# A change to a kernel

A Trainium2 kernel in raw Bass. Each change is traced through the code before it is run; then its result is given, and at the end why.

## The kernel

This version passes the check below. Parts that the changes do not touch are left out, as marked.

~~~python
from contextlib import ExitStack
import concourse.bass as bass
from concourse import mybir
ALU = mybir.AluOpType
ACT = mybir.ActivationFunctionType
AX = mybir.AxisListType
F32 = mybir.dt.float32
F16 = mybir.dt.float16
I32 = mybir.dt.int32
P = 128
HI, LO = 0, 1
PASSES = ((HI, HI), (LO, HI), (HI, LO))
SWB = 64.0
SH0 = SWB
SX = 8.0
SW = 64.0
SWC = 32.0
SH1 = SX * SWC
SA = 512.0
LORA_SCALE = 2.0
EPS_TOPK = 1e-6
FAR = 1e30
def build_program(nc, cond_gt, cond_er, xT, x, wc, mask, bias0, router, w0, wbase, bias1, lora_a, lora_b,
                  gate, w1, out):
    _, KT, N = xT.shape
    D = KT * P
    B = cond_er.shape[1]
    GH, TQ = wc.shape[1:3]
    Q = P // TQ
    E = gate.shape[2]
    S = N // B
    NT = N // P
    TPB = S // P
    PAIRS = E // 2
    PW = 2 * D
    NEXP, WE = w1.shape[1:]
    FT = 3
    F = (WE - FT * D) // (2 * KT)
    FS = [min(P, F - P * f) for f in range(FT)]
    SHARED = NEXP - E
    FLAT = NEXP * WE
    NP = NT
    PIECE = FLAT // NP
    K_TOP = 2
    TILES = (N * K_TOP + E * (P - 1)) // P
    PAD = E // 2
    LOOPS = (TILES - 5) // 2
    TWO = NT // 2
    SF = SHARED * F
    REST = SF % P
    ST = SF // P + 1
    SR = [P] * (ST - 1) + [REST]
    EARLY = 3 * ST
    DOWN = {ST + 1: 0, EARLY - 1: 1, EARLY + 1: 2}
    WARM = 14
    SCALED = {EARLY + 1: (0, 1), EARLY + 3: (2,), B * ST - 1: (3,)}
    ROW = 2 * D + 2
    w1_flat = w1.rearrange("p e w -> p (e w)")
    slot_rows = nc.dram_tensor("slot_rows", (TILES * P, ROW), F16).ap()
    results = nc.dram_tensor("results", (P + K_TOP * N, D), F32).ap()
    with ExitStack() as ctx:
        def sb(name, shape, dt, where=ctx):
            return where.enter_context(nc.sbuf_tensor(name, shape, dt))
        def sem(name):
            return ctx.enter_context(nc.semaphore(name))
        def flat(ap):
            return ap.rearrange("p a b -> p (a b)")
        xrow = sb("xrow", [P, NT, ROW], F16)
        hs = sb("hs", [P, 2, KT, N], F16)
        x1 = sb("x1", [P, NT, D], F32)
        w1s = sb("w1s", [P, 2, FLAT], F16)
        wls = sb("wls", [P, B, 2, KT, D], F16)
        rs = sb("rs", [P, 2, 2, KT, E], F16)
# ... lines 74 to 81 left out
        ident16 = sb("ident16", [P, P], F16)
        before = sb("before", [P, P], F16)
# ... lines 84 to 100 left out
        idx = sb("idx", [P, 2, NT], I32)
        tef = sb("tef", [1, TILES], F32)
        te = sb("te", [1, TILES], I32)
        te4 = sb("te4", [1, LOOPS, 4], I32)
        exp_warm = sb("exp_warm", [1, 1], F32)
        warm = sb("warm", [P, 512], F16)
        xs = xrow[:, :, 0:2 * D].rearrange("p t (a k n) -> p t a k n", a=2, k=KT)
        place = xrow[:, :, 2 * D:ROW].bitcast(I32)
        l0 = ExitStack()
        w0s = sb("w0s", [P, 2, KT, E * D], F16, l0)
        first = ExitStack()
        mask_in = sb("mask_in", [P, KT * D], F32, first)
        wacc = sb("wacc", [P, B, KT * D], F32, first)
        first.close()
        second = ExitStack()
        piece = sb("piece", [P, 2, PIECE], F32, second)
        la = sb("la", [P, D], F32, second)
        lb = sb("lb", [P, D], F32, second)
        lbw = sb("lbw", [P, 2, D], F32, second)
        wb_in = sb("wb_in", [P, KT * D], F32, second)
        wl = sb("wl", [P, 2, KT * D], F32, second)
        second.close()
        l0.close()
        sil = sb("sil", [P, 2, S], F32)
        prod = sb("prod", [P, 2, S], F32)
        rows = sb("rows", [P, 2, ROW], F16)
        rT = sb("rT", [P, 2, 2, KT, P], F16)
        ract = sb("ract", [P, 2, 2, F], F16)
        aT = sb("aT", [P, 2, FT, 2, P], F16)
        yb = sb("yb", [P, 2, D], F32)
        yg0 = sb("yg0", [P, K_TOP, TPB, D], F32)
        acts = sb("acts", [P, 2, ST, 2, S], F16)
        ids = sb("ids", [P, 2], I32)
        wc_in = x1[:].rearrange("p a b -> p (a b)").rearrange("p (h q w) -> p h q w", h=GH, q=TQ)
        w0_in = [w1s[:, hl, FLAT - (n + 1) * 2 * KT * PW:FLAT - n * 2 * KT * PW].bitcast(F32)
                 .rearrange("p (k w) -> p k w", k=KT) for hl in range(2) for n in range(2)]
        x_in = [w1s[:, hl, FLAT - 4 * KT * PW - (n + 1) * 2 * KT * S:FLAT - 4 * KT * PW - n * 2 * KT * S].bitcast(F32)
                .rearrange("p (k w) -> p k w", k=KT) for hl in range(2) for n in range(2)]
        YW = 2 * K_TOP * TPB * D
        yg = [yg0[:]] + [w1s[:, HI, FLAT - (n + 1) * YW:FLAT - n * YW].bitcast(F32)
                         .rearrange("p (k t d) -> p k t d", k=K_TOP, t=TPB) for n in range(B - 1)]
        bank = [ctx.enter_context(nc.psum_tensor(f"bank{i}", [P, 512], F32)) for i in range(8)]
        bank16 = [b[:].bitcast(F16) for b in bank]
        names = (
            "s_y",
            "s_mask",
# ... lines 147 to 185 left out
            "s_rank",
            "s_idx",
            "s_scat",
            "s_gu",
            "s_sil",
            "s_prod",
            "s_ahi",
            "s_alo",
            "s_dn",
            "s_acc",
            "s_ra",
            "s_rx",
            "s_rg",
            "s_ru",
            "s_rsil",
            "s_rprod",
            "s_rhi",
            "s_rlo",
            "s_rc",
            "s_rcx",
            "s_rd",
            "s_ry",
            "s_w1",
            "s_scaled",
            "s_add1",
            "s_cmb",
            "s_out",
        )
        sm = {n: sem(n) for n in names}
        s_wc = [sem(f"s_wc{c}") for c in range(2 * GH)]
        s_x1 = [sem(f"s_x1{c}") for c in range(2)]
        s_xin = [sem(f"s_xin{c}") for c in range(B)]
        s_w0in = [sem(f"s_w0in{c}") for c in range(PAIRS)]
        s_piece = [sem(f"s_piece{c}") for c in range(NP)]
        s_row = [sem(f"s_row{c}") for c in range(2)]
        s_ids = [sem(f"s_ids{c}") for c in range(2)]
        s_put = [sem(f"s_put{c}") for c in range(2)]
        s_yg = [sem(f"s_yg{c}") for c in range(B)]
        SMALL = 16 * 5
        PARTS = [slice(0, TPB), slice(TPB, 2 * TPB), slice(2 * TPB, NT)]
        ALL = slice(0, NT)
        block = ctx.enter_context(nc.Block())
        def w_gu(hl, k, g, f):
            full = SF - REST
            o = k * 2 * SF + (g * full + f * P if f < ST - 1 else 2 * full)
            return w1s[:, hl, o:o + (P if f < ST - 1 else 2 * REST)]
        def w_dn(hl, f):
            o = KT * 2 * SF + f * D
            return w1s[0:SR[f], hl, o:o + D]
        def chunk(c, hl):
            return xs[:, c * TPB:(c + 1) * TPB, hl].rearrange("p t k n -> p k t n")
        def side(i):
            return (i + i // EARLY) % 2
        def h_bank(i):
            return bank[(i + 4) % 6 if i < B * KT else 4 + i % 2]
        def turned():
            return bank[6][:, 0:2 * D].rearrange("p (t k n) -> p t k n", t=2, k=KT)
        def known(i):
            return not isinstance(i, int) or 0 <= i < TILES
        def again(i):
            return not isinstance(i, int) or i >= 2
        def landed(i, par):
            return i * 8 + (16 - 8 * par)
        def run_tiles(eng, step, ahead):
            for s in range(-2, 3):
                step(s, s % 2)
            pairs = (TILES - 3 - ahead) // 2
            with eng.Fori(0, pairs) as j:
                step(j * 2 + 3, 1)
                step(j * 2 + 4, 0)
            for s in range(3 + 2 * pairs, TILES + 1):
                step(s, s % 2)
        @block.sync
        def _(sp):
# ... lines 260 to 265 left out
            def load_x(c):
                sp.dma_start(x_in[c], xT[:, :, c * S:(c + 1) * S]).then_inc(s_xin[c], 16)
            def load_w0(j):
                sp.dma_start(w0_in[j], w0[:, :, j * PW:(j + 1) * PW]).then_inc(s_w0in[j], 16)
# ... lines 270 to 284 left out
            for i in range(NP):
# ... lines 286 to 290 left out
                if i >= 2:
                    first, end = ((i + n - 2) * TILES // (NP - 2) for n in range(2))
                    sp.dma_start(slot_rows[first * P:end * P, :].rearrange("(i p) w -> p i w", p=P),
                                 zrow[:].unsqueeze(1).to_broadcast([P, end - first, ROW])).then_inc(sm["s_zero"], 16)
            def load(i, par):
                sp.dma_start(rows[:, par], slot_rows[bass.ds(i * P, P), :]).then_inc(s_row[par], 16)
            def step(s, par):
                if known(s + 4):
                    sp.wait_ge(sm["s_ra"], s + 3)
                    load(s + 4, par)
                if known(s):
                    if again(s):
                        sp.wait_ge(s_put[par], landed(s - 2, par))
                    sp.dma_start(ids[:, par:par + 1].bitcast(F16),
                                 slot_rows[bass.ds(s * P, P), 2 * D:ROW]).then_inc(s_ids[par], 16)
            sp.wait_ge(sm["s_scat"], 16 * K_TOP * NT)
            load(0, 0)
            load(1, 1)
            run_tiles(sp, step, 4)
            sp.wait_ge(s_put[0], 16 * ((TILES + 1) // 2))
            sp.wait_ge(s_put[1], 16 * (TILES // 2))
            for c in range(B):
                for k in range(K_TOP):
# ... lines 314 to 322 left out
        def _(pool):
            done = [0]
            def link(ins):
                done[0] += 1
                ins.then_inc(sm["s_pool"], 1)
                pool.wait_ge(sm["s_pool"], done[0])
            link(nc.gpsimd.memset(ident[:], 0.0))
            link(nc.gpsimd.affine_select(out=ident[:], in_=ident[:], compare_op=ALU.not_equal, fill=1.0, base=0,
# ... lines 331 to 344 left out
            for i in range(NP):
                pool.wait_ge(sm["s_pcsc"], i + 1)
                nc.gpsimd.tensor_tensor(w1s[:, LO, i * PIECE:(i + 1) * PIECE], piece[:, i % 2],
                                        w1s[:, HI, i * PIECE:(i + 1) * PIECE], ALU.subtract).then_inc(sm["s_pclo"], 1)
            pool.wait_ge(sm["s_zero"], 16 * (NP - 2))
            pool.wait_ge(sm["s_idx"], 1)
            for k in range(K_TOP):
# ... lines 352 to 354 left out
                for t in range(NT):
                    if not k:
                        pool.wait_ge(sm["s_rows"], t + 1)
                    pool.indirect_dma_start(slot_rows, bass.IndirectOffsetOnAxis(idx[:, k, t:t + 1], 0),
                                            xrow[:, t], None).then_inc(sm["s_scat"], 16)
            for i in range(TILES):
                q = i % 2
                if i >= 1:
                    pool.wait_ge(s_put[1 - q], landed(i - 1, 1 - q))
                pool.wait_ge(s_ids[q], landed(i, q))
                pool.wait_ge(sm["s_ry"], i + 1)
                pool.indirect_dma_start(results, bass.IndirectOffsetOnAxis(ids[:, q:q + 1], 0),
                                        yb[:, q], None).then_inc(s_put[q], 16)
            for t in range(NT):
                c, q = t // TPB, t % TPB
# ... lines 370 to 374 left out
        def _(act):
            def h_hi(layer, c):
                act.wait_ge(sm["s_bsc"], 1)
                for o in range(KT):
                    i = layer * B * KT + c * KT + o
                    act.wait_ge(sm["s_h"], i + 1)
                    nc.scalar.activation(hs[:, HI, o, c * S:(c + 1) * S], h_bank(i)[:], ACT.Identity,
                                         bias=b_sc[:, layer, o:o + 1]).then_inc(sm["s_hhi"], 1)
            def w0_hi(j):
                act.wait_ge(s_w0in[j], 16)
                nc.scalar.activation(w0s[:, HI, :, j * PW:(j + 1) * PW], w0_in[j], ACT.Copy,
                                     scale=SW).then_inc(sm["s_w0hi"], 1)
            act.dma_start(b_in[:, 0], bias0).then_inc(sm["s_small"], 16)
            act.dma_start(b_in[:, 1], bias1).then_inc(sm["s_small"], 16)
# ... lines 389 to 393 left out
            act.wait_ge(sm["s_small"], SMALL)
            nc.scalar.activation(rs[:, :, HI], rin[:], ACT.Copy, scale=SW).then_inc(sm["s_rsp"], 1)
            def exps(n, tiles, scale):
                act.wait_ge(sm["s_exq"], n + 1)
                nc.scalar.activation(ex[:, tiles], ex[:, tiles], ACT.Exp, scale=scale).then_inc(sm["s_exp"], 1)
# ... lines 399 to 408 left out
            def add_bias(t):
                nc.scalar.activation(x1[:, t], x1[:, t], ACT.Identity, bias=BIAS[:, t:t + 1]).then_inc(sm["s_bias"], 1)
            def tr_hi(m):
                act.wait_ge(sm["s_tr"], m + 1)
                nc.scalar.activation(xs[:, 2 * m:2 * m + 2, HI], turned(), ACT.Copy, scale=SX).then_inc(sm["s_trhi"], 1)
            def copy_rows(c, tiles=(0, TPB - 1)):
                for t in range(c * TPB + tiles[0], c * TPB + tiles[1] + 1):
                    act.wait_ge(sm["s_rt"], t + 1)
                    nc.scalar.activation(xrow[:, t, 0:2 * D], bank16[4 + t % 2][:, 0:2 * D],
                                         ACT.Copy).then_inc(sm["s_rows"], 1)
            def split_piece(i):
                act.wait_ge(s_piece[i], 16)
                nc.scalar.activation(w1s[:, HI, i * PIECE:(i + 1) * PIECE], piece[:, i % 2], ACT.Copy,
                                     scale=SW).then_inc(sm["s_pchi"], 1)
                act.wait_ge(sm["s_pchi"], i + 1)
                nc.scalar.activation(piece[:, i % 2], piece[:, i % 2], ACT.Copy, scale=SW).then_inc(sm["s_pcsc"], 1)
            def wl_hi(b):
                act.wait_ge(sm["s_wlf"], b + 1)
                nc.scalar.activation(flat(wls[:, b, HI]), wl[:, b % 2], ACT.Copy).then_inc(sm["s_wlhi"], 1)
            for m in range(TWO):
                if m == 1 or m == 2:
# ... lines 430 to 452 left out
            def shared_act(i):
                c, f, p = i // ST, i % ST, side(i)
                M = SR[f]
                gate = bank[2 * p][0:P] if f < ST - 1 else bank[2 * p][REST:2 * REST]
                if i == 0:
                    tr_hi(TWO - 1)
                act.wait_ge(sm["s_gu"], i + 1)
                if i >= 2:
                    act.wait_ge(sm["s_prod"], i - 1)
                nc.scalar.activation(sil[0:M, p], gate, ACT.Silu, scale=1.0 / (SH1 * SW)).then_inc(sm["s_sil"], 1)
                if i == 1:
                    h_hi(1, B - 1)
                if i == 3:
                    copy_rows(B - 1, (0, 1))
                if i == 4:
                    copy_rows(B - 1, (2, 3))
                act.wait_ge(sm["s_prod"], i + 1)
                if f == 0 and c >= 2:
                    act.wait_ge(sm["s_dn"], (c - 1) * TPB)
                nc.scalar.activation(acts[0:M, c % 2, f, HI], prod[0:M, p], ACT.Copy).then_inc(sm["s_ahi"], 1)
            for i in range(EARLY):
                shared_act(i)
                if i == ST + 1:
                    exps(3, ALL, 1.0 / (SH1 * SW))
            def step(s, par):
                i, q = s + 1, 1 - par
                if known(i):
                    act.wait_ge(sm["s_rg"], i + 1)
                    if again(i):
                        act.wait_ge(sm["s_rprod"], i - 1)
                    nc.scalar.activation(sil[:, q, 0:F], bank[2 * q][:, 0:F], ACT.Silu,
                                         scale=1.0 / (SH1 * SW)).then_inc(sm["s_rsil"], 1)
                    act.wait_ge(sm["s_rprod"], i + 1)
                    if again(i):
                        act.wait_ge(sm["s_rc"], i - 1)
                    nc.scalar.activation(ract[:, q, HI], prod[:, q, 0:F], ACT.Copy).then_inc(sm["s_rhi"], 1)
                i = s - 1
                if known(i):
                    act.wait_ge(sm["s_rd"], i + 1)
                    if again(i):
                        act.wait_ge(s_put[q], landed(i - 2, q))
                    nc.scalar.activation(yb[:, q], bank[6 + q][:, 0:D], ACT.Copy).then_inc(sm["s_ry"], 1)
            act.wait_ge(sm["s_prod"], EARLY)
            run_tiles(act, step, 1)
            act.wait_ge(sm["s_rprod"], TILES)
            for i in range(EARLY, B * ST):
                shared_act(i)
                for c in SCALED.get(i, ()):
                    act.wait_ge(s_yg[c], 16 * K_TOP)
                    act.wait_ge(sm["s_w1"], 1)
                    for t in range(c * TPB, (c + 1) * TPB):
                        y = yg[c][:, 0, t % TPB]
                        nc.scalar.activation(y, y, ACT.Copy, scale=W1[:, t:t + 1]).then_inc(sm["s_scaled"], 1)
        @block.vector
        def _(dve):
            done = [0]
            def link(ins):
                done[0] += 1
                ins.then_inc(sm["s_dve"], 1)
                dve.wait_ge(sm["s_dve"], done[0])
            def h_lo(layer, c):
                for o in range(KT):
                    i = layer * B * KT + c * KT + o
                    dve.wait_ge(sm["s_hhi"], i + 1)
                    nc.vector.scalar_tensor_tensor(hs[:, LO, o, c * S:(c + 1) * S], h_bank(i)[:],
                                                   b_sc[:, layer, o:o + 1], hs[:, HI, o, c * S:(c + 1) * S],
                                                   ALU.add, ALU.subtract).then_inc(sm["s_hlo"], 1)
            def masked(b):
                dve.wait_ge(sm["s_mixed"], b + 1)
                nc.vector.scalar_tensor_tensor(wacc[:, b], bank[b][:], SWB, mask_in[:], ALU.mult,
                                               ALU.mult).then_inc(sm["s_wacc"], 1)
            def w0_lo(j):
                dve.wait_ge(sm["s_w0hi"], j + 1)
                cols = slice(j * PW, (j + 1) * PW)
                nc.vector.scalar_tensor_tensor(w0s[:, LO, :, cols], w0_in[j], SW, w0s[:, HI, :, cols],
                                               ALU.mult, ALU.subtract).then_inc(sm["s_w0lo"], 1)
            nc.vector.memset(warm[:], 0.0).then_inc(sm["s_warm"], 1)
            dve.wait_ge(sm["s_pool"], 2)
# ... lines 531 to 538 left out
            nc.vector.tensor_scalar(b_sc[:, 0], b_in[:, 0], SH0, None, ALU.mult)
            nc.vector.tensor_scalar(b_sc[:, 1], b_in[:, 1], SH1, None, ALU.mult).then_inc(sm["s_bsc"], 1)
            masked(1)
            dve.wait_ge(sm["s_rsp"], 1)
            nc.vector.scalar_tensor_tensor(rs[:, :, LO].rearrange("p a k e -> p a (k e)"),
                                           rin[:].rearrange("p a k e -> p a (k e)"), SW,
                                           rs[:, :, HI].rearrange("p a k e -> p a (k e)"),
                                           ALU.mult, ALU.subtract).then_inc(sm["s_rsp"], 1)
            masked(2)
            masked(3)
            h_lo(0, 0)
            def each(a, tiles):
                return a[:, tiles].unsqueeze(2).to_broadcast([P, tiles.stop - tiles.start, E])
            def per_expert(a):
                return a.unsqueeze(1).to_broadcast([P, NT, E])
            def top(src, best, onehot, tiles):
                h = tiles.stop - tiles.start
                link(nc.vector.tensor_reduce(best[:, tiles], src, AX.X, ALU.max))
                link(nc.vector.tensor_tensor(t1[:, tiles], src, each(best, tiles), ALU.is_equal))
                link(nc.vector.tensor_tensor(t1[:, tiles], t1[:, tiles],
                                             rank_e[:].unsqueeze(1).to_broadcast([P, h, E]), ALU.mult))
                link(nc.vector.tensor_reduce(K1[:, tiles], t1[:, tiles], AX.X, ALU.max))
                link(nc.vector.tensor_tensor(onehot[:, tiles], t1[:, tiles], each(K1, tiles), ALU.is_equal))
            def largest(tiles):
                top(lg[:, tiles], M1, oh1, tiles)
                nc.vector.tensor_tensor(ex[:, tiles], lg[:, tiles], each(M1, tiles),
                                        ALU.subtract).then_inc(sm["s_exq"], 1)
            def second(tiles):
                link(nc.vector.scalar_tensor_tensor(t2[:, tiles], oh1[:, tiles], -FAR, lg[:, tiles], ALU.mult, ALU.add))
                top(t2[:, tiles], M2, oh2, tiles)
                link(nc.vector.tensor_tensor(t1[:, tiles], oh1[:, tiles], oh2[:, tiles], ALU.add))
# ... lines 570 to 584 left out
            def take_logits(layer, part, tiles):
                dve.wait_ge(sm["s_log"], 5 if layer else part + 1)
                at = bank[6 + layer][:, tiles.start * E:tiles.stop * E].rearrange("p (t e) -> p t e", e=E)
                ins = nc.vector.tensor_copy(lg[:, tiles], at)
                ins.then_inc(sm["s_lg"], 1)
                dve.wait_ge(sm["s_lg"], 3 * layer + part + 1)
# ... lines 591 to 599 left out
            def tr_lo(m):
                dve.wait_ge(sm["s_trhi"], m + 1)
                nc.vector.scalar_tensor_tensor(xs[:, 2 * m:2 * m + 2, LO], turned(), SX, xs[:, 2 * m:2 * m + 2, HI],
                                               ALU.mult, ALU.subtract).then_inc(sm["s_trlo"], 1)
            def lora_scaled(b):
                if b >= 2:
                    dve.wait_ge(sm["s_lora"], b - 1)
                nc.vector.tensor_scalar(lbw[:, b % 2], lb[:], ercol[:, b:b + 1], LORA_SCALE * SWC, ALU.mult,
                                        ALU.mult).then_inc(sm["s_lbw"], 1)
            def wl_sum(b):
                dve.wait_ge(sm["s_lora"], b + 1)
                nc.vector.scalar_tensor_tensor(wl[:, b % 2], wb_in[:], SWC, bank[7][:], ALU.mult,
                                               ALU.add).then_inc(sm["s_wlf"], 1)
                if b + 1 < B:
                    lora_scaled(b + 1)
            def wl_lo(b):
                dve.wait_ge(sm["s_wlhi"], b + 1)
                nc.vector.tensor_tensor(flat(wls[:, b, LO]), wl[:, b % 2], flat(wls[:, b, HI]),
                                        ALU.subtract).then_inc(sm["s_wllo"], 1)
            dve.wait_ge(sm["s_lw"], 48)
            lora_scaled(0)
# ... lines 621 to 662 left out
            def shares1():
                dve.wait_ge(sm["s_exp"], 4)
                link(nc.vector.tensor_tensor(t1[:], oh1[:], oh2[:], ALU.add))
                link(nc.vector.tensor_tensor(t1[:], ex[:], t1[:], ALU.mult))
                link(nc.vector.tensor_reduce(S2, t1[:], AX.X, ALU.add))
                link(nc.vector.reciprocal(REC, S2))
                link(nc.vector.tensor_scalar(REC, REC, 1.0 / (SA * SW), None, ALU.mult))
                link(nc.vector.tensor_tensor(coef[:], t1[:], each(REC, ALL), ALU.mult))
                link(nc.vector.tensor_tensor(t1[:], oh1[:], coef[:], ALU.mult))
                link(nc.vector.tensor_reduce(W1, t1[:], AX.X, ALU.add))
                link(nc.vector.tensor_tensor(t1[:], oh2[:], coef[:], ALU.mult))
                nc.vector.tensor_reduce(W2, t1[:], AX.X, ALU.add).then_inc(sm["s_w1"], 1)
                dve.wait_ge(sm["s_w1"], 1)
            def groups():
                dve.wait_ge(sm["s_rank"], 1)
                link(nc.vector.tensor_scalar(cnt[:], bank[6][:, NT * E:NT * E + E], float(P - 1), None, ALU.add))
                link(nc.vector.tensor_scalar(cnt[:], cnt[:], 7, None, ALU.arith_shift_right))
                link(nc.vector.tensor_copy(scan[:, 0, PAD:], cnt[:]))
                for i, d in enumerate((1, 2, 4)):
                    a, b = scan[:, i % 2], scan[:, (i + 1) % 2]
                    link(nc.vector.tensor_tensor(b[:, PAD:], a[:, PAD:], a[:, PAD - d:PAD - d + E], ALU.add))
                upto = scan[:, 1, PAD:]
                link(nc.vector.tensor_tensor(base[:], upto, cnt[:], ALU.subtract))
            def slots():
                rank = bank[6][:, 0:NT * E].rearrange("p (t e) -> p t e", t=NT)
                link(nc.vector.scalar_tensor_tensor(t2[:], per_expert(base[:]), float(P), rank, ALU.mult, ALU.add))
                link(nc.vector.tensor_tensor(t1[:], oh1[:], t2[:], ALU.mult))
                link(nc.vector.tensor_reduce(W1, t1[:], AX.X, ALU.add))
                link(nc.vector.tensor_tensor(t1[:], oh2[:], t2[:], ALU.mult))
                link(nc.vector.tensor_reduce(W2, t1[:], AX.X, ALU.add))
                nc.vector.tensor_copy(idx[:], st[:, 7:9]).then_inc(sm["s_idx"], 1)
            def tile_experts():
                link(nc.vector.tensor_tensor(tile_no[:], tile_no[:],
                                             scan[0:1, 1, PAD:].unsqueeze(1).to_broadcast([1, TILES, E]), ALU.is_ge))
                link(nc.vector.tensor_reduce(tef[:], tile_no[:], AX.X, ALU.add))
                link(nc.vector.tensor_scalar(tef[:], tef[:], float(E - 1), float(WE), ALU.min, ALU.mult))
                link(nc.vector.tensor_scalar(te[:], tef[:], float(SHARED * WE), None, ALU.add))
                for n, first_tile in enumerate((2, 3, 5, 6)):
                    tiles = te[:, first_tile:first_tile + 2 * LOOPS - 1:2]
                    ins = nc.vector.tensor_copy(te4[:, :, n], tiles)
                ins.then_inc(sm["s_idx"], 1)
            def combine(t):
                c, q = t // TPB, t % TPB
                dve.wait_ge(sm["s_add1"], t + 1)
                nc.vector.scalar_tensor_tensor(x1[:, t], yg[c][:, 1, q], W2[:, t:t + 1], x1[:, t],
                                               ALU.mult, ALU.add).then_inc(sm["s_cmb"], 1)
            def shared_dve(i):
                c, f, p = i // ST, i % ST, side(i)
                M = SR[f]
                up = bank[2 * p + 1][0:M] if f < ST - 1 else bank[2 * p][0:M]
                dve.wait_ge(sm["s_sil"], i + 1)
                if i >= 2:
                    dve.wait_ge(sm["s_alo"], i - 1)
                    dve.wait_ge(sm["s_ahi"], i - 1)
                nc.vector.scalar_tensor_tensor(prod[0:M, p], up, SA / (SH1 * SW), sil[0:M, p], ALU.mult,
                                               ALU.mult).then_inc(sm["s_prod"], 1)
                if i == 1:
                    h_lo(1, B - 1)
                dve.wait_ge(sm["s_ahi"], i + 1)
                nc.vector.tensor_tensor(acts[0:M, c % 2, f, LO], prod[0:M, p], acts[0:M, c % 2, f, HI],
                                        ALU.subtract).then_inc(sm["s_alo"], 1)
            def accumulate(c, tiles=()):
                if c == B - 1:
                    dve.wait_ge(sm["s_cmb"], NT)
                for q in range(TPB):
                    t = c * TPB + q
                    dve.wait_ge(sm["s_dn"], t + 1)
                    nc.vector.scalar_tensor_tensor(x1[:, t], bank[4 + q][:, 0:D], 1.0 / (SA * SW), x1[:, t],
                                                   ALU.mult, ALU.add).then_inc(sm["s_acc"], 1)
                    if tiles:
                        combine(tiles[q])
            tr_lo(TWO - 1)
            for i in range(EARLY):
                shared_dve(i)
                if i == 2:
                    take_logits(1, 0, ALL)
                    largest(ALL)
                    second(ALL)
                    nc.vector.tensor_copy(sel16[:, NT:], t1[:]).then_inc(sm["s_sel"], 1)
                if i == 4:
                    groups()
                if i == 5:
                    slots()
                if i == 6:
                    tile_experts()
                if i in DOWN:
                    accumulate(DOWN[i])
            def step(s, par):
                i, q = s - 1, 1 - par
                if known(i):
                    dve.wait_ge(sm["s_rc"], i + 1)
                    if again(i):
                        dve.wait_ge(sm["s_rd"], i - 1)
                    n = FT - 1
                    nc.vector.tensor_copy(aT[:, q, 0:n].rearrange("p f a n -> p (f a n)").bitcast(F32),
                                          bank[5][:, 0:n * P])
                    nc.vector.tensor_copy(aT[0:FS[n], q, n].rearrange("p a n -> p (a n)").bitcast(F32),
                                          bank[5][0:FS[n], n * P:FT * P]).then_inc(sm["s_rcx"], 1)
                i = s + 2
                if known(i):
                    dve.wait_ge(sm["s_ra"], i + 1)
                    if again(i):
                        dve.wait_ge(sm["s_ru"], i - 1)
                    nc.vector.tensor_copy(rT[:, par].rearrange("p a k n -> p (a k n)").bitcast(F32),
                                          bank[4][:, 0:D]).then_inc(sm["s_rx"], 1)
                i = s + 1
                if known(i):
                    dve.wait_ge(sm["s_ru"], i + 1)
                    dve.wait_ge(sm["s_rsil"], i + 1)
                    nc.vector.scalar_tensor_tensor(prod[:, q, 0:F], bank[2 * q + 1][:, 0:F], SA / (SH1 * SW),
                                                   sil[:, q, 0:F], ALU.mult, ALU.mult).then_inc(sm["s_rprod"], 1)
                    dve.wait_ge(sm["s_rhi"], i + 1)
                    nc.vector.tensor_tensor(ract[:, q, LO], prod[:, q, 0:F], ract[:, q, HI],
                                            ALU.subtract).then_inc(sm["s_rlo"], 1)
            dve.wait_ge(sm["s_ahi"], EARLY)
            run_tiles(dve, step, 2)
            shares1()
            t = 0
            for i in range(EARLY, B * ST):
                shared_dve(i)
                if i in DOWN:
                    accumulate(DOWN[i], range(TPB))
                    t = TPB
                elif TPB <= t < 2 * TPB:
                    combine(t)
                    combine(t + 1)
                    t += 2
            for t in range(t, NT):
                combine(t)
            accumulate(B - 1)
        @block.tensor
        def _(pe):
            def group(out_ap, terms, s=None):
                for i, (l, r) in enumerate(terms):
                    mm = nc.tensor.matmul(out_ap, l, r, start=(i == 0), stop=(i == len(terms) - 1))
                if s is not None:
                    mm.then_inc(sm[s], 1)
                return mm
            pe.wait_ge(sm["s_warm"], 1)
            for _ in range(WARM):
                nc.tensor.matmul(bank[0][:], warm[:, 0:P], warm[:], start=True, stop=True)
            pe.wait_ge(sm["s_mix"], 1)
            for h in range(GH):
                pe.wait_ge(s_wc[2 * h], 16)
                pe.wait_ge(s_wc[2 * h + 1], 16)
                for b in range(B):
# ... lines 809 to 811 left out
                    if h == GH - 1:
                        mm.then_inc(sm["s_mixed"], 1)
            def project0(c):
                for o in range(KT):
                    i = c * KT + o
                    if i >= 6:
                        pe.wait_ge(sm["s_hlo"], i - 5)
                    group(h_bank(i)[:], [(wacc[:, c, k * D + o * P:k * D + (o + 1) * P], x_in[c][:, k])
                                         for k in range(KT)], "s_h")
            def project1(c):
                for o in range(KT):
                    i = B * KT + c * KT + o
                    pe.wait_ge(sm["s_hlo"], i - 1)
                    group(h_bank(i)[:].rearrange("p (t n) -> p t n", n=P),
                          [(wls[:, c, a, k, o * P:(o + 1) * P], xs[:, c * TPB:(c + 1) * TPB, b, k])
                           for k in range(KT) for a, b in PASSES], "s_h")
            def logits(layer, c):
                pe.wait_ge(sm["s_hlo"], (layer * B + c + 1) * KT)
                for t in range(c * TPB, (c + 1) * TPB):
                    mm = group(bank[6 + layer][:, t * E:(t + 1) * E],
                               [(hs[:, a, k, t * P:(t + 1) * P], rs[:, layer, b, k, :])
                                for k in range(KT) for a, b in PASSES])
                if c % 2 == 1 or (layer == 0 and c == 0):
                    mm.then_inc(sm["s_log"], 1)
            for c in range(B):
                pe.wait_ge(s_xin[c], 16)
# ... lines 838 to 843 left out
            def lora(b):
                pe.wait_ge(sm["s_lbw"], b + 1)
                if b >= 1:
                    pe.wait_ge(sm["s_wlf"], b)
                for k in range(KT):
                    mm = nc.tensor.matmul(bank[7][:, k * D:(k + 1) * D], la[:, k * P:(k + 1) * P], lbw[:, b % 2],
                                          start=True, stop=True)
                mm.then_inc(sm["s_lora"], 1)
            def transposes(m):
                pe.wait_ge(sm["s_comb"], (m + 1) * 2 * E)
                if m == 0:
                    pe.wait_ge(sm["s_bias"], 2)
                    pe.wait_ge(sm["s_lg"], 3)
                else:
                    pe.wait_ge(sm["s_trlo"], m)
                for a in range(2):
                    for k in range(KT):
                        o = (a * KT + k) * P
                        mm = nc.tensor.transpose(bank[6][:, o:o + P], x1[:, 2 * m + a, k * P:(k + 1) * P], ident[:])
                mm.then_inc(sm["s_tr"], 1)
            def token_rows(c, tiles):
                for t in range(c * TPB + tiles[0], c * TPB + tiles[1] + 1):
                    if t >= c * TPB + 2:
                        pe.wait_ge(sm["s_rows"], t - 1)
                    for a in range(2):
                        for k in range(KT):
                            o = (a * KT + k) * P
                            mm = nc.tensor.transpose(bank16[4 + t % 2][:, o:o + P], hs[:, a, k, t * P:(t + 1) * P],
                                                     ident16[:])
                    mm.then_inc(sm["s_rt"], 1)
            def layer1_input(c):
                pe.wait_ge(sm["s_trlo"], (c + 1) * TPB // 2)
                pe.wait_ge(sm["s_wllo"], c + 1)
                if c >= 1:
                    pe.wait_ge(sm["s_rows"], c * TPB)
                project1(c)
# ... lines 880 to 910 left out
            def down(c, parts=(range(ST),)):
                for part in parts:
                    pe.wait_ge(sm["s_alo"], c * ST + part[-1] + 1)
                    for q in range(TPB):
                        if part[0] == 0:
                            if c == 0:
                                pe.wait_ge(sm["s_rows"], NT)
                                pe.wait_ge(sm["s_idx"], 1)
                            else:
                                pe.wait_ge(sm["s_acc"], (c - 1) * TPB + q + 1)
                        for f in part:
                            for n, (a, b) in enumerate(PASSES):
                                mm = nc.tensor.matmul(bank[4 + q][:, 0:D],
                                                      acts[0:SR[f], c % 2, f, a, q * P:(q + 1) * P], w_dn(b, f),
                                                      start=(f == 0 and n == 0), stop=(f == ST - 1 and n == 2))
                        if part[-1] == ST - 1:
                            mm.then_inc(sm["s_dn"], 1)
            def gate_up(i, between=None):
                c, f, p = i // ST, i % ST, side(i)
                if i == 0:
                    pe.wait_ge(sm["s_pclo"], -(-SHARED * WE // PIECE))
                if i >= 2:
                    pe.wait_ge(sm["s_prod"], i - 1)
                else:
                    pe.wait_ge(sm["s_comb"], NT * E - 4 + 4 * i)
                for g in range(2 if f < ST - 1 else 1):
                    if g and between is not None:
                        transposes(between)
                    mm = group(bank[2 * p + g][0:P if f < ST - 1 else 2 * REST],
                               [(w_gu(a, k, g, f), hs[:, b, k, c * S:(c + 1) * S])
                                for k in range(KT) for a, b in PASSES])
                mm.then_inc(sm["s_gu"], 1)
            def ranks():
                pe.wait_ge(sm["s_sel"], 1)
                sel = sel16[:].rearrange("p t e -> p (t e)")
                nc.tensor.matmul(bank[6][:, 0:NT * E], before[:], sel[:, NT * E:], start=True, stop=False)
                for d in range(1, NT):
                    nc.tensor.matmul(bank[6][:, 0:NT * E], ones16[:], sel[:, (NT - d) * E:(2 * NT - d) * E],
                                     start=False, stop=(d == NT - 1))
                for t in range(NT, 2 * NT):
                    mm = nc.tensor.matmul(bank[6][:, NT * E:NT * E + E], ones16[:], sel[:, t * E:(t + 1) * E],
                                          start=(t == NT), stop=(t == 2 * NT - 1))
                mm.then_inc(sm["s_rank"], 1)
            def experts(ap):
                return nc.values_load_multi_w_load_instructions(
                    ap, engines=(nc.tensor.engine,), min_val=SHARED * WE, max_val=(NEXP - 1) * WE,
                    skip_runtime_bounds_check_because="the table's entries are clamped where it is made")[1]
            for i in range(EARLY):
                if i == EARLY - 1:
                    pe.wait_ge(sm["s_idx"], 2)
                    places = experts(te[0:1, 0:5])
                gate_up(i, TWO - 1 if i == 0 else None)
                if i == 1:
                    layer1_input(B - 1)
                if i == 2:
                    logits(1, B - 1)
                if i == 3:
                    token_rows(B - 1, (0, 1))
                if i == 4:
                    token_rows(B - 1, (2, 3))
                    ranks()
                if i in DOWN:
                    down(DOWN[i])
            def step(s, par, down_at, gate_at):
                q = 1 - par
                i = s + 2
                if known(i):
                    pe.wait_ge(s_row[par], landed(i, par))
                    if isinstance(i, int) and i == 1:
                        pe.wait_ge(sm["s_rx"], i)
                    for a in range(2):
                        for k in range(KT):
                            o = (a * KT + k) * P
                            mm = nc.tensor.transpose(bank16[4][:, o:o + P], rows[:, par, o:o + P], ident16[:])
                    mm.then_inc(sm["s_ra"], 1)
                i = s - 1
                if known(i):
                    pe.wait_ge(sm["s_rcx"], i + 1)
                    if again(i):
                        pe.wait_ge(sm["s_ry"], i - 1)
                    group(bank[6 + q][:, 0:D],
                          [(aT[0:FS[f], q, f, a], w1s[0:FS[f], b, bass.ds(down_at + (KT * 2 * F + f * D), D)])
                           for f in range(FT) for a, b in PASSES], "s_rd")
                i = s
                if known(i):
                    pe.wait_ge(sm["s_rlo"], i + 1)
                    for f in range(FT):
                        for a in range(2):
                            o = (2 * f + a) * P
                            mm = nc.tensor.transpose(bank16[5][0:FS[f], o:o + P],
                                                     ract[:, par, a, f * P:f * P + FS[f]], ident16[:])
                    mm.then_inc(sm["s_rc"], 1)
                i = s + 2
                if known(i):
                    pe.wait_ge(sm["s_rx"], i + 1)
                    for g, done in enumerate(("s_rg", "s_ru")):
                        group(bank[2 * par + g][:, 0:F],
                              [(rT[:, par, a, k], w1s[:, b, bass.ds(gate_at + (k * 2 + g) * F, F)])
                               for k in range(KT) for a, b in PASSES], done)
            pe.wait_ge(sm["s_acc"], TPB + 1)
            for s in range(-2, 3):
                step(s, s % 2, places[s - 1] if s >= 1 else None, places[s + 2])
            with pe.Fori(0, LOOPS) as j:
                a, b, c, d = experts(te4[0:1, bass.ds(j, 1), :].rearrange("p a b -> p (a b)"))
                step(j * 2 + 3, 1, a, c)
                step(j * 2 + 4, 0, b, d)
            places = experts(te[0:1, TILES - 3:TILES])
            for s in range(3 + 2 * LOOPS, TILES + 1):
                step(s, s % 2, places[s - 1 - (TILES - 3)], None)
                if s == TILES - 2:
                    gate_up(EARLY)
            pe.wait_ge(sm["s_rcx"], TILES)
            for i in range(EARLY, B * ST):
                if i > EARLY:
                    if i == EARLY + 1:
                        pe.wait_ge(sm["s_rprod"], TILES)
                    gate_up(i)
                if i in DOWN:
                    pe.wait_ge(sm["s_ry"], TILES)
                    down(DOWN[i])
            down(B - 1, (range(ST - 2), range(ST - 2, ST)))
def kernel(x, cond_8, L0_cond_weight, L0_cond_mask, L0_cond_bias, L0_ffn_router_w, L0_ffn_expert_weights,
           L1_cond_W_base, L1_cond_b_base, L1_cond_As, L1_cond_Bs, L1_ffn_gate_w, L1_ffn_exp_gate,
           L1_ffn_exp_up, L1_ffn_exp_down, L1_ffn_sh_gate, L1_ffn_sh_up, L1_ffn_sh_down):
    import numpy as np
    import concourse.bacc as bacc
    from concourse.bass_utils import run_bass_kernel_spmd
    Bb, S, D = x.shape
    N, KT = Bb * S, D // P
    E, R, _ = L1_cond_As.shape
    F = L1_ffn_exp_gate.shape[2]
    TQ = 4
    def by_k(a):
        return np.ascontiguousarray(a.reshape(KT, P, -1).transpose(1, 0, 2))
    def swiglu_rows(wg, wu, wd):
        n = wg.shape[0]
        gu = np.concatenate([wg, wu], axis=2).reshape(n, KT, P, 2 * F).transpose(2, 0, 1, 3).reshape(P, n, -1)
        ft = -(-F // P)
        dn = np.zeros((n, ft * P, D), wd.dtype)
        dn[:, :F] = wd
        dn = dn.reshape(n, ft, P, D).transpose(2, 0, 1, 3).reshape(P, n, -1)
        return np.concatenate([gu, dn], axis=2)
    def side_by_side(wg, wu, wd):
        g, u = (w.transpose(1, 0, 2).reshape(D, -1) for w in (wg, wu))
        full = g.shape[1] // P * P
        gu = np.concatenate([g[:, :full], u[:, :full], u[:, full:], g[:, full:]], axis=1)
        dn = np.zeros((full + P, D), wd.dtype)
        dn[:g.shape[1]] = wd.reshape(-1, D)
        return np.concatenate([w.reshape(-1, P, w.shape[1]).transpose(1, 0, 2).reshape(P, -1)
                               for w in (gu, dn)], axis=1)
# ... lines 1061 to 1085 left out
    aps = {n: nc.dram_tensor(n, a.shape, mybir.dt.from_np(a.dtype), kind="ExternalInput").ap()
           for n, a in ins.items()}
    out = nc.dram_tensor("out", (P, N // P, D), F32, kind="ExternalOutput").ap()
# ... lines 1089 to 1092 left out
~~~

## The check

Each version is built for the chip and then run in the instruction-level simulator with its race detector on. The run must end, and the outputs must be finite and agree with the reference within bounds. A version can fail by a data race, a semaphore race, a deadlock, NaN or inf, wrong values, a read of memory that it has not written, or a refusal by the build. The simulator fills memory that was never written with NaN and refuses most reads of bytes that still belong to an earlier tile.

## Change 1, to the kernel above

~~~diff
--- before.py
+++ after.py
@@ -37,6 +37,7 @@
     FT = 3
     F = (WE - FT * D) // (2 * KT)
     FS = [min(P, F - P * f) for f in range(FT)]
+    FW = FT * P
     SHARED = NEXP - E
     FLAT = NEXP * WE
     NP = NT
@@ -125,7 +126,6 @@
         prod = sb("prod", [P, 2, S], F32)
         rows = sb("rows", [P, 2, ROW], F16)
         rT = sb("rT", [P, 2, 2, KT, P], F16)
-        ract = sb("ract", [P, 2, 2, F], F16)
         aT = sb("aT", [P, 2, FT, 2, P], F16)
         yb = sb("yb", [P, 2, D], F32)
         yg0 = sb("yg0", [P, K_TOP, TPB, D], F32)
@@ -201,8 +201,6 @@
             "s_rprod",
             "s_rhi",
             "s_rlo",
-            "s_rc",
-            "s_rcx",
             "s_rd",
             "s_ry",
             "s_w1",
@@ -480,18 +478,19 @@
                     act.wait_ge(sm["s_rg"], i + 1)
                     if again(i):
                         act.wait_ge(sm["s_rprod"], i - 1)
-                    nc.scalar.activation(sil[:, q, 0:F], bank[2 * q][:, 0:F], ACT.Silu,
+                    nc.scalar.activation(sil[:, q, 0:FW], bank[2 * q][:, 0:FW], ACT.Silu,
                                          scale=1.0 / (SH1 * SW)).then_inc(sm["s_rsil"], 1)
                     act.wait_ge(sm["s_rprod"], i + 1)
                     if again(i):
-                        act.wait_ge(sm["s_rc"], i - 1)
-                    nc.scalar.activation(ract[:, q, HI], prod[:, q, 0:F], ACT.Copy).then_inc(sm["s_rhi"], 1)
-                i = s - 1
+                        act.wait_ge(sm["s_rd"], i - 1)
+                    nc.scalar.activation(aT[:, q, :, HI], prod[:, q, 0:FW].rearrange("p (f n) -> p f n", f=FT),
+                                         ACT.Copy).then_inc(sm["s_rhi"], 1)
+                i = s
                 if known(i):
                     act.wait_ge(sm["s_rd"], i + 1)
                     if again(i):
-                        act.wait_ge(s_put[q], landed(i - 2, q))
-                    nc.scalar.activation(yb[:, q], bank[6 + q][:, 0:D], ACT.Copy).then_inc(sm["s_ry"], 1)
+                        act.wait_ge(s_put[par], landed(i - 2, par))
+                    nc.scalar.activation(yb[:, par], bank[6 + par][:, 0:D], ACT.Copy).then_inc(sm["s_ry"], 1)
             act.wait_ge(sm["s_prod"], EARLY)
             run_tiles(act, step, 1)
             act.wait_ge(sm["s_rprod"], TILES)
@@ -697,7 +696,7 @@
                 link(nc.vector.tensor_reduce(tef[:], tile_no[:], AX.X, ALU.add))
                 link(nc.vector.tensor_scalar(tef[:], tef[:], float(E - 1), float(WE), ALU.min, ALU.mult))
                 link(nc.vector.tensor_scalar(te[:], tef[:], float(SHARED * WE), None, ALU.add))
-                for n, first_tile in enumerate((2, 3, 5, 6)):
+                for n, first_tile in enumerate((3, 4, 5, 6)):
                     tiles = te[:, first_tile:first_tile + 2 * LOOPS - 1:2]
                     ins = nc.vector.tensor_copy(te4[:, :, n], tiles)
                 ins.then_inc(sm["s_idx"], 1)
@@ -748,17 +747,7 @@
                 if i in DOWN:
                     accumulate(DOWN[i])
             def step(s, par):
-                i, q = s - 1, 1 - par
-                if known(i):
-                    dve.wait_ge(sm["s_rc"], i + 1)
-                    if again(i):
-                        dve.wait_ge(sm["s_rd"], i - 1)
-                    n = FT - 1
-                    nc.vector.tensor_copy(aT[:, q, 0:n].rearrange("p f a n -> p (f a n)").bitcast(F32),
-                                          bank[5][:, 0:n * P])
-                    nc.vector.tensor_copy(aT[0:FS[n], q, n].rearrange("p a n -> p (a n)").bitcast(F32),
-                                          bank[5][0:FS[n], n * P:FT * P]).then_inc(sm["s_rcx"], 1)
-                i = s + 2
+                i, q = s + 2, 1 - par
                 if known(i):
                     dve.wait_ge(sm["s_ra"], i + 1)
                     if again(i):
@@ -769,11 +758,11 @@
                 if known(i):
                     dve.wait_ge(sm["s_ru"], i + 1)
                     dve.wait_ge(sm["s_rsil"], i + 1)
-                    nc.vector.scalar_tensor_tensor(prod[:, q, 0:F], bank[2 * q + 1][:, 0:F], SA / (SH1 * SW),
-                                                   sil[:, q, 0:F], ALU.mult, ALU.mult).then_inc(sm["s_rprod"], 1)
+                    nc.vector.scalar_tensor_tensor(prod[:, q, 0:FW], bank[2 * q + 1][:, 0:FW], SA / (SH1 * SW),
+                                                   sil[:, q, 0:FW], ALU.mult, ALU.mult).then_inc(sm["s_rprod"], 1)
                     dve.wait_ge(sm["s_rhi"], i + 1)
-                    nc.vector.tensor_tensor(ract[:, q, LO], prod[:, q, 0:F], ract[:, q, HI],
-                                            ALU.subtract).then_inc(sm["s_rlo"], 1)
+                    nc.vector.tensor_tensor(aT[:, q, :, LO], prod[:, q, 0:FW].rearrange("p (f n) -> p f n", f=FT),
+                                            aT[:, q, :, HI], ALU.subtract).then_inc(sm["s_rlo"], 1)
             dve.wait_ge(sm["s_ahi"], EARLY)
             run_tiles(dve, step, 2)
             shares1()
@@ -972,7 +961,6 @@
                 if i in DOWN:
                     down(DOWN[i])
             def step(s, par, down_at, gate_at):
-                q = 1 - par
                 i = s + 2
                 if known(i):
                     pe.wait_ge(s_row[par], landed(i, par))
@@ -983,43 +971,35 @@
                             o = (a * KT + k) * P
                             mm = nc.tensor.transpose(bank16[4][:, o:o + P], rows[:, par, o:o + P], ident16[:])
                     mm.then_inc(sm["s_ra"], 1)
-                i = s - 1
-                if known(i):
-                    pe.wait_ge(sm["s_rcx"], i + 1)
-                    if again(i):
-                        pe.wait_ge(sm["s_ry"], i - 1)
-                    group(bank[6 + q][:, 0:D],
-                          [(aT[0:FS[f], q, f, a], w1s[0:FS[f], b, bass.ds(down_at + (KT * 2 * F + f * D), D)])
-                           for f in range(FT) for a, b in PASSES], "s_rd")
                 i = s
                 if known(i):
                     pe.wait_ge(sm["s_rlo"], i + 1)
-                    for f in range(FT):
-                        for a in range(2):
-                            o = (2 * f + a) * P
-                            mm = nc.tensor.transpose(bank16[5][0:FS[f], o:o + P],
-                                                     ract[:, par, a, f * P:f * P + FS[f]], ident16[:])
-                    mm.then_inc(sm["s_rc"], 1)
+                    if again(i):
+                        pe.wait_ge(sm["s_ry"], i - 1)
+                    group(bank[6 + par][:, 0:D],
+                          [(aT[0:FS[f], par, f, a], w1s[0:FS[f], b, bass.ds(down_at + (KT * 2 * F + f * D), D)])
+                           for f in range(FT) for a, b in PASSES], "s_rd")
                 i = s + 2
                 if known(i):
                     pe.wait_ge(sm["s_rx"], i + 1)
                     for g, done in enumerate(("s_rg", "s_ru")):
-                        group(bank[2 * par + g][:, 0:F],
-                              [(rT[:, par, a, k], w1s[:, b, bass.ds(gate_at + (k * 2 + g) * F, F)])
-                               for k in range(KT) for a, b in PASSES], done)
+                        for f in range(FT):
+                            mm = group(bank[2 * par + g][:, f * P:(f + 1) * P],
+                                       [(w1s[:, b, bass.ds(gate_at + ((k * 2 + g) * F + f * P), P)], rT[:, par, a, k])
+                                        for k in range(KT) for a, b in PASSES])
+                        mm.then_inc(sm[done], 1)
             pe.wait_ge(sm["s_acc"], TPB + 1)
             for s in range(-2, 3):
-                step(s, s % 2, places[s - 1] if s >= 1 else None, places[s + 2])
+                step(s, s % 2, places[s] if s >= 0 else None, places[s + 2])
             with pe.Fori(0, LOOPS) as j:
                 a, b, c, d = experts(te4[0:1, bass.ds(j, 1), :].rearrange("p a b -> p (a b)"))
                 step(j * 2 + 3, 1, a, c)
                 step(j * 2 + 4, 0, b, d)
             places = experts(te[0:1, TILES - 3:TILES])
-            for s in range(3 + 2 * LOOPS, TILES + 1):
-                step(s, s % 2, places[s - 1 - (TILES - 3)], None)
+            for s in range(3 + 2 * LOOPS, TILES):
+                step(s, s % 2, places[s - (TILES - 3)], None)
                 if s == TILES - 2:
                     gate_up(EARLY)
-            pe.wait_ge(sm["s_rcx"], TILES)
             for i in range(EARLY, B * ST):
                 if i > EARLY:
                     if i == EARLY + 1:
~~~

### Trace

1. The hunks in order.
- `FW = FT * P` = 384 is added.
- `ract` and the semaphores `s_rc`, `s_rcx` are removed.
- ACT step: Silu widens to `0:FW` of `bank[2*q]` and `sil`. The HI copy writes `aT[:, q, :, HI]` behind `s_rd`. The `yb` copy moves to tile s, `bank[6+par]`.
- `te4` first tiles become (3, 4, 5, 6).
- DVE step: the `bank[5]` evacuation goes. `prod` widens to FW. LO is written to `aT[:, q, :, LO]`.
- PE step: the `bank16[5]` transposes go. Down runs for tile s into `bank[6+par]`. Gate/up swap operands, three groups per bank. The `places` indices shift, the tail ends at TILES−1, and the final `s_rcx` wait goes.

2. Sizes. `wacc[:, b]` of KT·D columns is written from a whole 512-column bank, so KT²·128 = 512, KT = 2, D = 256. `h_bank(i)[:]` fills S columns, so S = 512 and TPB = 4. `masked(0..3)` gives B = 4, NT = 16. The scan (1, 2, 4) suggests E = 8, so TILES = (4096+1016)//128 = 39 and LOOPS = 17. FW = 384 fits a bank and `sil`/`prod` rows. F is not printed; FT = 3 means 256 < F ≤ 384.

3. Does the wide stationary operand stay in written memory? The slice starts at `gate_at + (k*2+g)*F + f*P` and is P wide. The worst case k=1, g=1, f=2 ends at 3F+384, below WE = 4F+768. For f=2 the extra columns are neighbouring finite weights of the same expert. They land on partitions FS[2]..127 of `bank`, `sil`, `prod` and `aT`. Down reads `aT[0:FS[f], par, f, a]` only, so they never reach the result. Magnitudes match true gate/up values except in the last case, where up picks down-weights. An fp16 overflow there is unlikely but cannot be bounded from the printed lines.

4. Is the stationary operand legal? `group` calls `nc.tensor.matmul(out_ap, l, r)`, and `l` is now `w1s[:, b, bass.ds(gate_at + ..., P)]`. `gate_at` comes from `experts(...)`, a value loaded into a PE register, in the prologue too (`places[s + 2]`). Before the change the register-addressed `w1s` slice was always the second, moving operand, and the stationary ones (`rT`, `aT`) were static. The stationary operand is loaded by a separate LDWEIGHTS instruction. Whether that instruction accepts a register-held start address, the Trainium skill does not say. This question stays open and would show at build time.

5. Three groups per bank. Each has `start=(i == 0)` and finishes before the next begins. The Trainium skill, "PSUM — Partial Sum Buffer", states that a first matmul clears the written-bits of the bank but not its data. Columns 0:128 and 128:256 keep their sums while 256:384 is built. The increment sits on the last matmul, and the Trainium skill, "TensorE: Matmul & The Clock Gate", states that matmuls start and end in program order. Readers therefore see all 384 columns written.

6. `aT[:, q]` for tile i = s+1, q = i%2. ACT writes HI after `s_rprod >= i+1` and, for i ≥ 2, `s_rd >= i-1`, meaning down(i−2) has finished reading. DVE writes LO after `s_rhi >= i+1`, which inherits that wait. PE reads after `s_rlo >= i+1`. For i=2, ACT at s=1 needs `s_rd >= 1`, given by PE at s=0, whose down(0) needs `s_rlo >= 1` from DVE at s=−1. No cycle arises. Shapes are [P, 3, 128] on both sides.

7. Gate/up(s+2) overwrites `bank[2*par+g]`, last read for tile s. Earlier in the same PE step stands `pe.wait_ge(sm["s_rlo"], i + 1)`. LO(s) follows HI(s), which follows prod(s) and Silu(s). For s = −2, −1 the unchanged `s_acc >= TPB+1` precedes the loop. `prod[:, q]` is rewritten for tile i only after `s_ru >= i+1`, which follows the same `s_rlo` wait for tile i−2.

8. Removed `s_rcx` wait in PE step s: what did it order? DVE step s−1 copied `bank[5]` for tile s−2, then `bank[4]` for tile s+1. The transposes of tile s+2 into `bank16[4]` need that `bank[4]` copy done. PE step s−1 waits `s_rx >= (s+1)+1` before gate/up(s+1), so the order holds. At s=−1 the explicit `s_rx >= 1` also stands.

9. Banks 6 and 7. Down(i) into `bank[6+par]` waits `s_ry >= i-1`. First uses moved one step earlier: tile 0 at s=0 in bank 6, tile 1 at s=1 in bank 7. Earlier users are `down(1)` and `accumulate(1)` (ST+1 and EARLY−1 in DOWN), reading `bank[4+q]` for t = 4..7 with `s_acc` 5..8. PE waits only for `s_acc >= 5`, but `s_rlo >= 1` comes from DVE's run_tiles, after `accumulate(1)` in DVE order. Several DVE operations and waits lie between. The old code relied on `s_rcx` in the same transitive manner, and PE step −2 already waits `s_rx >= 1`, from the first DVE operation after the accumulate. The Trainium skill, PSUM page, gives VectorE a strict FIFO queue; an increment two steps later covers the reads.

10. ACT `yb` copy for tile s waits `s_rd >= s+1` and `s_put[par] >= landed(s-2, par)`. For s=2 that is 16, and for s=3 it is 8+8 = 16, one DMA each. The pool put of tile i needs `s_ry >= i+1` and the ids load. SP's ids load for s needs `s_ra >= s+3` from PE step s, issued before down(s). That chain is acyclic.

11. Loop bounds. ACT has pairs = (39−4)//2 = 17, s = 3..36, touching tiles ≤ 37. The tail s = 37, 38, 39 gives `yb` 37 and 38, so `s_ry` ends at 39. PE loop j=0 runs down 3, 4 and gate 5, 6; j=16 runs down 35, 36 and gate 37, 38. `te[:, 3:36:2]` has 17 entries, 3..35, and 4..36 likewise. The tail s = 37, 38 uses `places[1]`, `places[2]` of `te[36:39]`, which are tiles 37 and 38. The prologue uses `places[0..4]` of five.

12. Tail. `gate_up(EARLY)` at s=37 follows `s_rlo >= 38`; its bank side is as before. Does `shared_act(EARLY)` or `shared_dve` clobber `prod`? ACT keeps `s_rprod >= TILES` and has issued HI(38) earlier. The removed `s_rcx >= TILES` guarded `bank[5]` reads that no longer exist. Later `down` still waits `s_ry >= TILES`, and PE's down(38) waited `s_rlo >= 39`.

13. Weighing. The synchronisation, indices and values all trace clean. The one new kind of operand is the register-addressed stationary slice of step 4, which no printed line shows legal and which the passing code avoided on both routed matmuls at the cost of extra transposes. That refusal would come at build, before any run. The junk-column overflow of step 3 ranks lower. A build refusal is forecast narrowly over a pass.

Verdict before the run: the build refuses it (chance of passing: 38 in 100).

### Result

The version failed with a data race.

~~~text
RaceCondition: Single-core race (core 0)
WRITE(acts) without proper synchronization with prior op READ(piece) which is Pool instruction #33, but this WRITE is only synchronized with Pool instructions through #31.
Prior Instruction I-295 :  PL TensorTensor wait:S[s_pcsc]>=16 out=[dt.float16@w1s_set+42160:[[43520, 128], [1, 1360]]] in=[dt.float32@piece_set+1360:[[2720, 128], [1, 1360]], dt.float16@w1s_set+20400:[[43520, 128], [1, 1360]]] op=AluOpType.subtract  update:S[s_pclo]++1
Current Instruction I-878 : ACT Activation wait:S[s_prod]>=1 out=[dt.float16@acts_set:[[12288, 128], [1, 512]]] in=[dt.float32@prod_set:[[1024, 128], [1, 512]], 0, 1, 0] func=ActivationFunctionType.Copy  update:S[s_ahi]++1
~~~

## Trying a fix

The prior read is Pool's subtraction for piece 15: `s_pcsc>=16`, `piece_set+1360`, the upper half of `piece`. The current write is the HI copy in `shared_act(0)`. Both buffers share recycled space. With F = 352, removing `ract` lowers `acts` by 2·2·352·2 = 2816 bytes per partition. Counted without padding from the base of `w0s`, `piece` ends at 16384 + 10880 = 27264; `acts` started at 28424 and now starts at 25608. Instruction #33 is the sixteenth piece, so #31 is the fourteenth. `gate_up(0)` asks only for `ceil(4352/1360)` = 4 pieces, and nothing printed makes ACT wait for the last two. The line that sets it off is the deletion of `ract`. A repair that leaves `acts` on bytes of `piece` must order the first write of `acts` after all NP `s_pclo` increments. A wait there keeps the freed space; dead padding would only hide the dependency. DVE's LO write inherits it through `s_ahi`.

~~~diff
--- before.py
+++ after.py
@@ -466,4 +466,6 @@
                     copy_rows(B - 1, (2, 3))
                 act.wait_ge(sm["s_prod"], i + 1)
+                if i == 0:
+                    act.wait_ge(sm["s_pclo"], NP)
                 if f == 0 and c >= 2:
                     act.wait_ge(sm["s_dn"], (c - 1) * TPB)
~~~

The wait covers Pool through #33 before ACT touches `acts`, and later writes follow it. It should not deadlock: Pool's subtractions need piece loads and ACT's splits, which likely all stand before `shared_act(0)` in left-out lines. The newly covered `la` and old `wacc` bytes are last read by PE ahead of the first `s_gu`. Remaining risks are another overlap from the shifted buffers, or a routed-loop fault not yet reached. The routed waits and indices recount correctly, so a pass is favoured. Chance of passing: 83 in 100.

The patched version passed the check.

The run confirms that the added wait closes the reported race without a deadlock; the patched version was not run on a chip. It cures the fault and keeps the whole change, giving up overlap between ACT's first `acts` write and Pool's last subtractions. "dead padding would only hide the dependency" is false: disjoint bytes leave none. The try called the split order only likely, since the calls of `split_piece` stand in left-out lines. The printed ACT code from `shared_act` on calls it nowhere, so every split stands earlier. The piece loads rest on left-out lines, and the passing run shows that they do not block the wait. The try's list of newly covered bytes left out the first 136 bytes of `lb` (28288 to 28424). DVE reads these in `lora_scaled`, which it calls nowhere from its first `shared_dve` on, so those reads stand before its first `s_prod`.

## Why change 1 failed

The rule comes from the message: a write to reused bytes must be ordered after every earlier read of them. Before the change only placement protected these lines, since `acts` lay clear of `piece`. The Trainium skill, "Trainium Architecture — The Big Picture", calls unsynchronised access by two engines a real hazard: on a chip a late Pool read would corrupt `w1s[:, LO]` (not run).

The trace in hindsight. Step 1 noted "`ract` and the semaphores `s_rc`, `s_rcx` are removed", and no later step followed the SBUF consequence. The printed `second.close()` and `l0.close()` above `sil` show that the tensors declared after them reuse released bytes. The start of `acts` at 25608, counted without padding, does not depend on F, and `piece` ends at 16384 + NEXP·WE/2. `SCALED` suggests ST ≥ 5, hence SHARED ≥ 2, so they overlap for any F above 270.

Step 13's "The synchronisation, indices and values all trace clean" was therefore false. Step 4's register-addressed stationary slice was ranked first although only an open question; the failing version built, and the patched version keeps it. The patched version also keeps step 3's junk columns without failing the check. Step 9's parenthesis slips without effect on the result: `DOWN` maps `ST + 1` to 0, so `down(1)` and `accumulate(1)` run only at `EARLY - 1`.

To carry over. When a change adds, removes, resizes or moves an SBUF tensor in or after a closed scope, recompute the offsets of the tensors that follow. For each one that now lands on released bytes, find what orders its writes to them after the last reads and writes of the old tensor there.
